# A change to a kernel

A Trainium2 kernel in raw Bass for eight cores. Each change is traced through the code before it is run; then its result is given, and at the end why.

## The inputs

From the reference program:

~~~python
kernel_name = 'mk_decoder_preln_d2_seqx_r8_3ff1eb'
~~~

The reference program's inputs, by name, type and shape, before any split over the cores:

~~~text
x: float32 [8, 128, 128]
ctx_1024: float32 [8, 128, 128]
L0_attn_Wq: float32 [128, 256]
L0_attn_Wk: float32 [128, 256]
L0_attn_Wv: float32 [128, 1024]
L0_attn_Wo: float32 [1024, 128]
L0_xattn_wq1: float32 [16, 8, 8]
L0_xattn_wk1: float32 [16, 8, 8]
L0_xattn_wq2: float32 [16, 8, 8]
L0_xattn_wk2: float32 [16, 8, 8]
L0_xattn_wv: float32 [16, 8, 8]
L0_xattn_wo: float32 [128, 128]
L0_xattn_gain: float32 []
L0_ffn_scores: float32 [512, 8]
L0_ffn_expert_weights: float32 [512, 2]
L0_ffn_expert_indices: int32 [512, 2]
L0_ffn_w1: float32 [8, 128, 512]
L0_ffn_w2: float32 [8, 512, 128]
L0_ffn_bias: float32 [128]
L1_attn_w_qkv: float32 [384, 128]
L1_attn_w_out: float32 [128, 128]
L1_attn_b_out: float32 [128]
L1_xattn_Wq_c: float32 [128, 128]
L1_xattn_bq_c: float32 [128]
L1_xattn_Wk_s: float32 [128, 128]
L1_xattn_bk_s: float32 [128]
L1_xattn_Wv_s: float32 [128, 128]
L1_xattn_bv_s: float32 [128]
L1_xattn_Wq_s: float32 [128, 128]
L1_xattn_bq_s: float32 [128]
L1_xattn_Wk_c: float32 [128, 128]
L1_xattn_bk_c: float32 [128]
L1_xattn_Wv_c: float32 [128, 128]
L1_xattn_bv_c: float32 [128]
L1_xattn_Wg: float32 [128, 256]
L1_xattn_bg: float32 [128]
L1_ffn_Wqkv: float32 [6, 128, 3072]
L1_ffn_q_scale: float32 [6, 64]
L1_ffn_k_scale: float32 [6, 64]
L1_ffn_Wo: float32 [6, 1024, 128]
L1_ffn_ln_g: float32 [6, 128]
L1_ffn_ln_b: float32 [6, 128]
L1_ffn_W1: float32 [6, 128, 682]
L1_ffn_b1: float32 [6, 682]
L1_ffn_W2: float32 [6, 341, 128]
L1_ffn_b2: float32 [6, 128]
~~~

## The kernel

This version passes the check below. Parts that the changes do not touch are left out, as marked.

~~~python
from contextlib import ExitStack
import numpy as np
import concourse.bass as bass
from concourse import mybir
P = 128
B, S, D = 8, 128, 128
H = 16
G = 4
NG = H // G
BANK = 512
BANKS = 8
HD_A, VD_A = 16, 64
HD_S = 8
# ... lines 14 to 16 left out
HD_F, WINDOW, DEPTH, INNER, DI = 64, 32, 6, 1024, 341
HALF = HD_F // 2
DH = D // 2
QC = INNER // P
# ... lines 21 to 24 left out
START_DUM = 2
# ... lines 26 to 32 stand in the diff
BF16 = mybir.dt.bfloat16
# ... lines 34 to 36 left out
AX = mybir.AxisListType.X
# ... lines 38 to 40 left out
LAST = after_attn(DEPTH - 1) + 1
def columns(*parts):
    at, first = {}, 0
# ... lines 44 to 47 left out
TAB, TAB_N = columns(("ident", P), ("own16", P // HD_A), ("own8", H), ("causalT", S), ("band", S), ("shift", P),
                     ("rot", 4 * HD_F), ("cos", HD_S), ("sin", HD_S))
# ... lines 50 to 52 left out
LVEC, LVEC_N = columns(("qk_scale", DEPTH * 4 * HD_F), ("b2", DEPTH * D))
# ... lines 54 to 56 left out
WC, WC_N = columns(("Wk_s", D), ("Wq_s", D), ("Wv_s", D), ("Wq_c", D), ("Wk_c", D), ("Wv_c", D), ("Wg", 2 * D),
# ... lines 58 to 61 left out
    first, n = at[name]
# ... lines 63 to 67 left out
def heads(ap, n):
    return ap.rearrange("p (h e) -> p h e", h=n)
class Core:
# ... lines 71 to 73 left out
        self.banks = ctx.enter_context(nc.psum_tensor("banks", [P, BANKS, BANK], F32))
        self.bank = [self.banks[:, i, :] for i in range(BANKS)]
# ... lines 76 to 83 left out
        self.y, self.yT = self.sb("y", [P, INNER]), self.sb("yT", [P, INNER])
# ... lines 85 to 94 left out
    def sb(self, name, shape, dt=F32):
        return self.ctx.enter_context(self.nc.sbuf_tensor(name, shape, dt))
# ... lines 97 to 102 left out
    def load_act_table(self, function):
        n = self.table_loads
        self.table_loads += 1
        self.nc.scalar.activation(self.table_scratch[:, n:n + 1], self.v[:, 0, VWF - 1:VWF], function)
    def keep_clock(self, bank, n):
        for _ in range(n):
# ... lines 109 to 111 left out
        self.core, self.nc = core, core.nc
# ... lines 113 to 154 left out
class SoftmaxHeads:
# ... lines 156 to 158 left out
        self.core, self.nc, self.scale = core, core.nc, float(HD_S) ** -0.5
        self.mx = [core.sb(f"{name}_row_max{i}", [P, G]) for i in range(self.RING)]
        self.dif = [core.sb(f"{name}_less_max{i}", [P, BANK]) for i in range(2)]
        sems = ("scores_ready", "max_done", "dif_done", "exp_done", "turned", "probT_done", "values_done")
        (self.scores_ready, self.max_done, self.dif_done, self.exp_done, self.turned, self.probT_done,
         self.values_done) = (core.sem(f"{name}_{n}") for n in sems)
    def scores(self, u):
        return self.core.bank[self.SCORE_BANKS[u % self.RING]]
# ... lines 167 to 184 left out
    def act_exp(self, act, u):
# ... lines 186 to 188 left out
        self.nc.scalar.activation(self.core.prob[u % NG][:, :], self.dif[u % 2][:, :], ACT.Exp,
                                  scale=self.scale).then_inc(self.exp_done, 1)
# ... lines 191 to 211 left out
        self.core = core
    def sync(self, sp):
        core, dram = self.core, self.core.dram
# ... lines 215 to 217 left out
        core, dram = self.core, self.core.dram
# ... lines 219 to 222 left out
        core, nc = self.core, self.core.nc
# ... lines 224 to 227 left out
        core, nc = self.core, self.core.nc
        pe.wait_ge(core.filled, 1)
        for _ in range(START_DUM):
            nc.tensor.matmul(core.bank[7][:, :], core.prob[0][:, 0:P], core.prob[0][:, :], start=True, stop=True)
    def scalar(self, act):
        core, nc = self.core, self.core.nc
# ... lines 234 to 236 left out
class Context:
    def __init__(self, core):
        self.core, self.nc = core, core.nc
# ... lines 240 to 248 left out
        self.k_stored, self.v_stored = core.sem("diff_k_stored"), core.sem("diff_v_stored")
# ... lines 250 to 258 left out
        nc, bank = self.nc, self.core.bank
# ... lines 260 to 263 left out
        nc, bank = self.nc, self.core.bank
# ... lines 265 to 272 left out
        nc, bank = self.nc, self.core.bank
# ... lines 274 to 276 left out
        nc, bank = self.nc, self.core.bank
# ... lines 278 to 282 left out
        nc, bank = self.nc, self.core.bank
# ... lines 284 to 289 left out
    def cross_scalar(self, act):
        nc, bank = self.nc, self.core.bank
        act.wait_ge(self.cross_proj, 1)
        act.wait_ge(self.wc_in, 16)
        for i, n in enumerate(("bk_s", "bq_s")):
            nc.scalar.activation(self.qk_s[:, i, :], bank[7][:, i * S:(i + 1) * S], ACT.Identity,
                                 bias=part(self.wc, WC, n)).then_inc(self.cross_stored, 1)
# ... lines 297 to 308 left out
        self.core, self.nc, self.ln, self.context = core, core.nc, ln, context
# ... lines 310 to 313 left out
        self.sq = at.dif
        self.rz = core.sb("taylor_rz", [P, 2, NG, G])
# ... lines 316 to 321 left out
        self.scores = [core.bank[4], core.bank[5]]
        self.out = [core.bank[6], core.bank[7]]
        self.half = [core.bank[2], core.bank[3]]
        self.TURNS = [(0, 4, 1), (4, 2, 2), (6, 2, 3)]
        self.ybank = [core.bank[2], core.bank[3], core.bank[4]]
# ... lines 327 to 336 left out
        nc, core = self.nc, self.core
# ... lines 338 to 341 left out
        for bank, n in ((1, "q"), (0, "k")):
# ... lines 343 to 350 left out
        def scores(g):
            if g == 0:
                pe.wait_ge(self.k_stored, 1)
            pe.wait_ge(self.qz_ready, g + 1)
            if g >= 2:
                pe.wait_ge(self.squared, g - 1)
            nc.tensor.matmul(self.scores[g % 2][:, :], self.kT[:, g * G * HD_A // P, :],
                             self.qz[:, g * G:(g + 1) * G, :], start=True, stop=True).then_inc(self.scores_ready, 1)
        def values(g):
            pe.wait_ge(self.v_stored, g // 2 + 1)
            pe.wait_ge(self.masked, g + 1)
            if g >= 2:
                pe.wait_ge(self.y_ready, g - 1)
            for j in range(G):
                last = nc.tensor.matmul(self.out[g % 2][:, j * VWF:(j + 1) * VWF],
                                        core.probT[g][:, j * S:(j + 1) * S], core.v[:, g * G + j, :], start=True,
                                        stop=True)
            last.then_inc(self.out_ready, 1)
        def turn_y(i):
            first, n, group = self.TURNS[i]
            pe.wait_ge(self.y_ready, group + 1)
            if i == 1:
                pe.wait_ge(self.context.v_stored, 1)
            for c in range(n):
                last = nc.tensor.transpose(self.ybank[i][:, c * S:(c + 1) * S],
                                           core.y[:, (first + c) * P:(first + c + 1) * P], core.table("ident"))
            last.then_inc(self.y_turned, 1)
        def output(i):
            first, n, _ = self.TURNS[i]
            pe.wait_ge(self.w_in["o"], 16)
            pe.wait_ge(self.yT_stored, i + 1)
            for c in range(first, first + n):
                last = nc.tensor.matmul(core.bank[0][:, 0:D], core.yT[:, c * P:(c + 1) * P],
                                        part(self.w, WT, "o")[:, c * D:(c + 1) * D], start=(c == 0),
                                        stop=(c == QC - 1))
            last.then_inc(self.o_ready, 1)
# ... lines 387 to 407 left out
        nc, core = self.nc, self.core
# ... lines 409 to 412 left out
        def store_v(i):
            act.wait_ge(core.filled, len(core.fills))
            act.wait_ge(self.v_proj, i + 1)
            nc.scalar.copy(core.v[:, 8 * i:8 * i + 8, 0:VD_A], heads(self.half[i][:, :], 8)).then_inc(
                self.v_stored, 1)
# ... lines 418 to 432 left out
        for i, (first, n, _) in enumerate(self.TURNS):
# ... lines 434 to 438 left out
        nc, core = self.nc, self.core
# ... lines 440 to 486 left out
        self.core, self.nc, self.ln, self.context = core, core.nc, ln, context
# ... lines 488 to 505 left out
        self.scores = [core.bank[i] for i in (4, 5, 0, 7)]
        self.ring = len(self.scores)
        self.mx, self.nb = ([core.sb(f"diff_{n}{i}", [P, G]) for i in range(self.ring)]
                            for n in ("row_max", "exp_bias"))
# ... lines 510 to 516 left out
        nc, core = self.nc, self.core
# ... lines 518 to 525 left out
        def scores(*units):
            for u in units:
                m, g = u % MAPS, u // MAPS
                pe.wait_ge(self.context.kz_ready, u + 1)
                if u >= self.ring:
                    pe.wait_ge(self.exp_done, u - self.ring + 1)
                nc.tensor.matmul(self.scores[u % self.ring][:, :], self.qT[:, m, :],
                                 self.context.kz[:, m, g * G:(g + 1) * G, :], start=True, stop=True).then_inc(
                    self.scores_ready, 1)
# ... lines 535 to 542 left out
        def values(g):
            if g == 0:
                pe.wait_ge(self.chain, 2)
            pe.wait_ge(self.probT_done, g + 1)
            for j in range(G):
                h = g * G + j
                last = nc.tensor.matmul(self.out[:, h * HD_S:(h + 1) * HD_S], core.probT[g][:, j * S:(j + 1) * S],
                                        core.vs[:, h, 0:HD_S], start=True, stop=True)
            last.then_inc(self.values_done, 1)
# ... lines 552 to 576 left out
        nc, core = self.nc, self.core
# ... lines 578 to 609 left out
        nc, core = self.nc, self.core
# ... lines 611 to 620 left out
        def maxima(*units):
            for u in units:
                i = u % self.ring
                dve.wait_ge(self.scores_ready, u + 1)
                nc.vector.tensor_reduce(self.mx[i][:, :], heads(self.scores[i][:, :], G), AX, ALU.max).then_inc(
                    self.nb_ready, 1)
                dve.wait_ge(self.nb_ready, 2 * u + 1)
                if u >= self.ring:
                    dve.wait_ge(self.exp_done, u - self.ring + 1)
                nc.vector.tensor_scalar(self.nb[i][:, :], self.mx[i][:, :], -self.SCALE, None, ALU.mult).then_inc(
                    self.nb_ready, 1)
# ... lines 632 to 677 left out
        self.core, self.nc, self.ln = core, core.nc, ln
# ... lines 679 to 719 left out
        nc, core = self.nc, self.core
# ... lines 721 to 745 left out
        nc, core = self.nc, self.core
# ... lines 747 to 754 left out
        nc, core = self.nc, self.core
# ... lines 756 to 767 left out
class Rope:
    DVE_KEYS = 2
    def __init__(self, core, ln, at, own_queries):
        self.core, self.nc, self.ln = core, core.nc, ln
# ... lines 772 to 777 left out
        self.rz, self.on = core.sb("rope_rz", [P, H]), core.sb("rope_o", [P, H, HD_S])
# ... lines 779 to 792 left out
    def own_keys(self, engine, g, keys):
        hs = slice(g * G, (g + 1) * G)
        return engine.tensor_tensor(self.kz[:, hs, :], over(keys[:, 0:S], G),
                                    along(self.core.table("own8")[:, hs], S), ALU.mult)
    def tensor(self, pe):
        nc, core, at = self.nc, self.core, self.at
# ... lines 799 to 813 left out
        def scores(g):
            if g < self.DVE_KEYS:
                pe.wait_ge(self.kz_ready, g + 1)
            else:
                pe.wait_ge(self.kz_late_ready, g - self.DVE_KEYS + 1)
            at.pe_scores(pe, g, self.qT[:, :], self.kz[:, g * G:(g + 1) * G, :])
        def values(g):
            if g == 0:
                pe.wait_ge(self.v_stored, 1)
            at.pe_values(pe, g, self.out[:, g * G * VWS:], g * G)
# ... lines 824 to 838 left out
    def scalar(self, act):
        nc, core, at = self.nc, self.core, self.at
# ... lines 841 to 843 left out
        nc.scalar.activation(core.vs[:, :, 0:HD_S], heads(core.bank[2][:, 0:D], H), ACT.Copy,
                             scale=self.ln.rstd[:, :]).then_inc(self.v_stored, 1)
# ... lines 846 to 857 left out
        nc, core, at = self.nc, self.core, self.at
# ... lines 859 to 892 left out
class Cross:
    def __init__(self, core, ln, context):
        self.core, self.nc, self.ln, self.context = core, core.nc, ln, context
# ... lines 896 to 901 left out
        self.rz = core.sb("cross_rz", [P, 2])
# ... lines 903 to 914 left out
        nc, core, bank = self.nc, self.core, self.core.bank
# ... lines 916 to 951 left out
    def scalar(self, act):
        nc, core, bank = self.nc, self.core, self.core.bank
        self.ln.act(act, CROSS - 1)
        for i, n in enumerate(("bq_c", "bk_c")):
            act.wait_ge(self.qk_proj, i + 1)
            nc.scalar.activation(self.qk_c[:, i, :], bank[1 - i][:, 0:S], ACT.Identity,
                                 bias=part(self.context.wc, WC, n)).then_inc(self.qk_stored, 1)
        act.wait_ge(self.nmax_done, 1)
        for m in range(2):
            nc.scalar.activation(self.p[:, m, :], bank[3][:, m * S:(m + 1) * S], ACT.Exp, bias=self.nmx[:, m:m + 1],
                                 scale=self.SCALE).then_inc(self.exp_done, 1)
# ... lines 963 to 968 left out
    def vector(self, dve):
        nc, core, bank = self.nc, self.core, self.core.bank
# ... lines 971 to 975 left out
        nc.vector.tensor_reduce(self.mx[:, :], heads(bank[3][:, 0:2 * S], 2), AX, ALU.max).then_inc(self.chain, 1)
# ... lines 977 to 979 left out
        dve.wait_ge(self.out_ready, 1)
        o3 = bank[5][:, :].rearrange("p (m c) -> p m c", m=2)
        nc.vector.reciprocal(self.rz[:, :], o3[:, :, D]).then_inc(self.chain, 1)
        dve.wait_ge(self.chain, 2)
        for m, n in enumerate(("bv_s", "bv_c")):
            nc.vector.scalar_tensor_tensor(self.att[:, m, :], o3[:, m, 0:D], self.rz[:, m:m + 1], core.vector(n),
                                           ALU.mult, ALU.add).then_inc(self.att_ready, 1)
# ... lines 987 to 990 left out
        nc.vector.tensor_tensor(core.x[:, :], core.x[:, :], self.att[:, 1, :], ALU.add).then_inc(self.chain, 1)
        dve.wait_ge(self.th_ready, 1)
        dve.wait_ge(self.chain, 3)
        nc.vector.scalar_tensor_tensor(self.gd[:, :], self.th[:, :], 1.0, self.df[:, :], ALU.add, ALU.mult).then_inc(
            self.chain, 1)
        dve.wait_ge(self.chain, 5)
        nc.vector.scalar_tensor_tensor(core.x[:, :], self.gd[:, :], 0.5, core.x[:, :], ALU.mult, ALU.add).then_inc(
            core.x_ready, 1)
# ... lines 999 to 1005 stand in the diff
        self.core, self.nc, self.ln = core, core.nc, ln
        self.w = [core.sb(f"w_local{i}", [P, WL_N]) for i in range(RING_L - 1)] + [moe_w[:, 0:WL_N]]
        work = diff_kz[:, :, :, :].rearrange("p m (i q) s -> p (m i) (q s)", q=G).rearrange(
            "p n (h e) -> p n h e", e=HD_F)
        self.rot = [core.sb(f"rot{i}", [P, 2, 2 * HD_F]) for i in range(2)]
        self.x0 = core.sb("x_before", [P, D])
        self.xsT = core.sb("xsT", [P, S])
        self.sq, self.t1 = [work[:, i] for i in range(NG)], [work[:, NG + i] for i in range(2)]
# ... lines 1014 to 1022 stand in the diff
        self.mx = [core.sb(f"row_max{i}", [P, G]) for i in range(2)]
        self.nb = [core.sb(f"exp_bias{i}", [P, G]) for i in range(2)]
        self.rz = [core.sb(f"rz{i}", [P, G]) for i in range(2)]
        self.xh = core.sb("ffn_x_hat", [P, D])
# ... lines 1027 to 1039 stand in the diff
         self.fxh_turned, self.xn_ready, self.x_summed, self.x_turned, self.x_late_ready, self.next_xT_ready,
# ... lines 1041 to 1044 left out
        bank = core.bank
        self.piece = [core.banks[:, 0:2, 0:G * HD_F]] + [
            bank[i][:, :].rearrange("p (k n) -> p k n", k=2) for i in (2, 3, 4)]
# ... lines 1048 to 1061 stand in the diff
        return part(self.w[l % RING_L], WL, name)
    def loaded(self, eng, l):
        eng.wait_ge(self.w_in[l % RING_L], 16 * (l // RING_L + 1))
    def sync(self, sp):
        for l in range(DEPTH):
            if l == RING_L - 1:
                sp.wait_ge(self.core.x_ready, EXPERT)
            elif l >= RING_L:
                sp.wait_ge(self.core.x_ready, after_attn(l - RING_L + 1))
            sp.dma_start(self.w[l % RING_L][:, :], self.core.dram["w_local"][l]).then_inc(self.w_in[l % RING_L], 16)
    def gpsimd(self, pool):
        nc, core = self.nc, self.core
        def rotation(l):
            if l >= 2:
                pool.wait_ge(self.t_ready, NG * (l - 1))
            first = LVEC["qk_scale"][0] + l * 4 * HD_F
# ... lines 1078 to 1098 stand in the diff
                                    ALU.mult).then_inc(self.kn_ready, 1)
        pool.wait_ge(core.lvec_in, 16)
        pool.wait_ge(core.tab_rest_in, 16)
        rotation(0)
# ... lines 1103 to 1124 stand in the diff
    def tensor(self, pe):
        pe.wait_ge(self.core.tab_rest_in, 16)
        for l in range(DEPTH):
            self.attention_tensor(pe, l)
            self.ffn_tensor(pe, l)
    def attention_tensor(self, pe, l):
        nc, core = self.nc, self.core
        ident, shift = core.table("ident"), core.table("shift")
        n0, p0, t0 = NG * l, self.NP * l, self.NT * l
# ... lines 1134 to 1143 left out
        def project_first(kind):
            cols = slice(kind * G * HD_F, (kind + 1) * G * HD_F)
            nc.tensor.matmul(self.piece[0][:, kind, :], self.xsT[:, :], self.wl(l, "qkv")[:, cols], start=True,
                             stop=True).then_inc(self.qk_proj, 1)
        def project(bank, k, done):
            nc.tensor.matmul(bank[:, :], self.xsT[:, :], self.wl(l, "qkv")[:, k * BANK:(k + 1) * BANK], start=True,
                             stop=True).then_inc(done, 1)
# ... lines 1151 to 1157 stand in the diff
            last.then_inc(self.q_turned, 1)
        def turn_k(g):
            if g >= 1:
                pe.wait_ge(self.k_stored, n0 + g)
            pe.wait_ge(self.kn_ready, n0 + g + 1)
            kn = self.kn[g % 2][:, :, :].rearrange("p h e -> p (h e)")
            for c in range(2):
                last = nc.tensor.transpose(self.turned_k[:, c * S:(c + 1) * S], kn[:, c * P:(c + 1) * P], ident)
            last.then_inc(self.k_turned, 1)
        def scores(k):
            first, n = self.PARTS[k]
# ... lines 1169 to 1178 stand in the diff
            pe.wait_ge(self.k_stored, n0 + g + 1)
            for h in range(0, n, 2):
                c = (first + h) % G // 2
                last = nc.tensor.matmul(self.scores[k][:, h * S:(h + 2) * S], self.qT[g % 2][:, c, :],
                                        self.kz[g % 2][:, c, :, :], start=False, stop=(h + 2 == n))
            last.then_inc(self.scores_ready, 1)
        def p_stored(k):
            if k in self.P_BY_DVE:
                pe.wait_ge(self.p_dve, len(self.P_BY_DVE) * l + self.P_BY_DVE.index(k) + 1)
            else:
                pe.wait_ge(self.p_act, len(self.P_BY_ACT) * l + self.P_BY_ACT.index(k) + 1)
        def turn_p(k):
            first, n = self.PARTS[k]
# ... lines 1192 to 1198 stand in the diff
                                           core.prob[h // G][:, h % G * S:(h % G + 1) * S], ident)
# ... lines 1200 to 1211 stand in the diff
                last = nc.tensor.matmul(self.out[k][:, (h - first) * VWF:(h - first + 1) * VWF],
                                        core.probT[h // G][:, h % G * S:(h % G + 1) * S], core.v[:, h, :], start=True,
                                        stop=True)
            last.then_inc(self.out_ready, 1)
        def turn_y(i):
# ... lines 1217 to 1289 stand in the diff
        ident, shift = core.table("ident"), core.table("shift")
# ... lines 1291 to 1294 left out
        if l + 1 < DEPTH:
# ... lines 1296 to 1309 left out
        if l + 1 < DEPTH:
# ... lines 1311 to 1320 left out
    def scalar(self, act):
        for l in range(DEPTH):
            self.attention_scalar(act, l)
            self.ffn_scalar(act, l)
    def attention_scalar(self, act, l):
# ... lines 1326 to 1332 stand in the diff
            act.wait_ge(self.next_xT_ready, l)
            nc.scalar.activation(self.xsT[0:DH, :], self.next_xT[0:DH, 0:S], ACT.Identity,
                                 bias=self.wl(l - 1, "b2")[0:DH, :]).then_inc(self.xsT_ready, 1)
        def square(g):
            act.wait_ge(self.qk_proj, self.halves_done(l, g))
            nc.scalar.square(self.sq[g][:, :, :], self.piece[g]).then_inc(self.sq_ready, 1)
        def square_first(kind):
# ... lines 1340 to 1348 stand in the diff
                self.v_stored, 1)
        def store_q(g):
            act.wait_ge(self.q_turned, n0 + g + 1)
            if g >= 2:
                act.wait_ge(self.scores_ready, p0 + g - 1)
            nc.scalar.copy(self.qT[g % 2][:, :, :], self.turned_q[:, 0:2 * S]).then_inc(self.q_stored, 1)
        def store_k(g):
            act.wait_ge(self.k_turned, n0 + g + 1)
            if g >= 2:
                act.wait_ge(self.scores_ready, p0 + g - 1)
            for j in range(2):
                rows = slice(j * HD_F, (j + 1) * HD_F)
                last = nc.scalar.copy(self.kz[g % 2][rows, :, j, :],
                                      self.turned_k[rows, 0:2 * S].rearrange("p (c s) -> p c s", c=2))
            last.then_inc(self.k_stored, 1)
        def exponent(k):
            first, n = self.PARTS[k]
            g = first // G
            act.wait_ge(self.nb_ready, p0 + k + 1)
# ... lines 1368 to 1375 stand in the diff
            at = first % G * S
            act.wait_ge(self.p_turned, p0 + k + 1)
            nc.scalar.copy(core.probT[first // G][:, at:at + n * S], self.turned_p(k)[:, 0:n * S]).then_inc(
                self.p_act, 1)
# ... lines 1380 to 1414 stand in the diff
    def ffn_scalar(self, act, l):
        nc, core = self.nc, self.core
        self.loaded(act, l)
        b1 = self.wl(l, "b1")
        for c in range(NF):
# ... lines 1420 to 1427 stand in the diff
        self.ln.dve_moments(dve, LOCAL_IN - 1, core.x[:, :])
# ... lines 1429 to 1432 left out
        for l in range(DEPTH):
            self.attention_vector(dve, l)
            self.ffn_vector(dve, l)
    def attention_vector(self, dve, l):
        nc, core = self.nc, self.core
        n0, p0 = NG * l, self.NP * l
        rot = self.rot[l % 2]
        def by_kind(ap):
            return ap.unsqueeze(2).to_broadcast([P, 2, G, ap.shape[2]])
# ... lines 1442 to 1447 stand in the diff
            t1 = self.t1[i][:, :, :].rearrange("p (k h) e -> p k h e", k=2)
# ... lines 1449 to 1455 stand in the diff
            ps = self.piece[g].rearrange("p k (h e) -> p k h e", h=G)
            t2 = self.t2[i][:, :, :].rearrange("p (k h) e -> p k h e", k=2)
            nc.vector.tensor_tensor(t2[:, :, :, 0:HALF], ps[:, :, :, HALF:], by_kind(rot[:, :, HD_F:HD_F + HALF]),
# ... lines 1459 to 1467 stand in the diff
            nc.vector.tensor_reduce(self.mx[k % 2][:, 0:n], heads(self.scores[k][:, 0:n * S], n), AX, ALU.max).then_inc(
                self.max_ready, 1)
        def exp_bias(k):
# ... lines 1471 to 1493 stand in the diff
        def store_p(k):
            first, n = self.PARTS[k]
            dve.wait_ge(self.p_turned, p0 + k + 1)
            nc.vector.tensor_copy(core.probT[first // G][:, 0:n * S], self.turned_p(k)[:, 0:n * S]).then_inc(
                self.p_dve, 1)
# ... lines 1499 to 1536 stand in the diff
        maxima(4)
        exp_bias(4)
# ... lines 1539 to 1545 stand in the diff
# ... lines 1546 to 1548 left out
        store_y(3)
# ... lines 1550 to 1552 left out
        for cols, done in ((slice(DH, D), self.x_late_ready), (slice(0, DH), core.x_ready)):
            nc.vector.tensor_tensor(core.x[:, cols], core.x[:, cols], self.o[:, cols], ALU.add).then_inc(done, 1)
    def ffn_vector(self, dve, l):
        nc, core = self.nc, self.core
        use = LOCAL_IN + l
# ... lines 1558 to 1574 left out
        first = LVEC["b2"][0] + l * D
# ... lines 1576 to 1594 left out
        core = self.core
# ... lines 1596 to 1598 left out
def decoder(nc, dram, out):
    with ExitStack() as ctx:
        core = Core(nc, ctx, dram)
# ... lines 1602 to 1608 left out
        with nc.Block() as block:
            @block.sync
            def _(sp):
# ... lines 1612 to 1625 left out
            def _(pe):
# ... lines 1627 to 1636 left out
            def _(act):
# ... lines 1638 to 1645 left out
            def _(dve):
# ... lines 1647 to 1653 left out
            def _(pool):
# ... lines 1655 to 1661 left out
def _tables():
# ... lines 1663 to 1672 left out
    scale = ((half + 0.4 * HD_F) / (1.4 * HD_F))[None, :] ** power[:, None]
    rot = np.concatenate([np.cos(f), np.cos(f), -np.sin(f), np.sin(f)], 1)
    scale = np.concatenate([scale] * 4, 1)
# ... lines 1676 to 1742 left out
~~~

## The check

Each version is built for the chip and then run in the instruction-level simulator with its race detector on. The run must end, and the outputs must be finite and agree with the reference within bounds. A version can fail by a data race, a semaphore race, a deadlock, NaN or inf, wrong values, a read of memory that it has not written, or a refusal by the build. The simulator fills memory that was never written with NaN and refuses most reads of bytes that still belong to an earlier tile. The race detector takes semaphore waits and drains, with what follows from them, as order. Queue order serves between TensorE's matmuls and transposes, except in the row-tile case below; on another engine it does not order a compute instruction's write after an earlier compute instruction's read, whatever the distance. It also counts as data races, when nothing orders them, two engines on one PSUM bank and 32-partition quadrant, reads included; two matmuls from different row tiles of one tiling mode into one bank and quadrant; and two Pool instructions in which different Q7 cores both read or both write the same 16 partitions, the cores being counted from each operand's start partition. A wait on an engine's compute instruction covers its earlier compute instructions. Most reads of SBUF or PSUM bytes last written under another tensor's name are refused, padding included.

## Change 1, to the kernel above

~~~diff
--- before.py
+++ after.py
@@ -26,7 +26,7 @@
 IN_DUM, ATTN_DUM, MOMENTS_DUM = 2, 2, 7
 QK_SCALE, MASKED = 8.0, -1e30
 LN_EPS = 1e-5
-NORM_FLOOR = 1e-12
+NORM_FLOOR2 = 1e-24
 VWF = HD_F + 1
 VWS = HD_S + 1
 F32 = mybir.dt.float32
@@ -999,7 +999,8 @@
 class Local:
     PARTS = [(0, 4), (4, 4), (8, 4), (12, 2), (14, 2)]
     NP = len(PARTS)
-    P_BY_DVE, P_BY_ACT = (0, 1, 2), (3, 4)
+    P_BY_DVE, P_BY_ACT = (0, 1, 2, 4), (3,)
+    Y_BY_DVE, Y_BY_ACT = (3,), (0, 1, 2)
     TURNS = [(0, 4, 1), (4, 2, 2), (6, 1, 3), (7, 1, 4)]
     NT = len(TURNS)
     def __init__(self, core, ln, moe_w, moe_h, diff_kz):
@@ -1014,9 +1015,8 @@
         self.t2 = [work[:, NG + 2 + i] for i in range(2)]
         self.sm = [core.sb(f"qk_rotated{i}", [P, 2 * G, HD_F]) for i in range(2)]
         self.kn = [core.sb(f"k_norm{i}", [P, G, HD_F]) for i in range(2)]
-        self.ssq, self.norm, self.normc = ([core.sb(f"{n}{i}", [P, 2 * G]) for i in range(NG)]
-                                           for n in ("ssq", "norm", "norm_floor"))
-        self.z = [core.sb(f"row_sums{i}", [P, G]) for i in range(NG)]
+        self.ssq, self.ssc, self.ln_ssq = ([core.sb(f"{n}{i}", [P, 2 * G]) for i in range(NG)]
+                                           for n in ("ssq", "ssq_floor", "ssq_log"))
         self.rn = [core.sb(f"rn{i}", [P, 2 * G]) for i in range(NG)]
         self.qT = [core.sb(f"qT{i}", [P, 2, S]) for i in range(2)]
         self.kz = [core.sb(f"own_kT{i}", [P, 2, 2, S]) for i in range(2)]
@@ -1027,13 +1027,13 @@
         self.xnT = core.sb("ffn_xnT", [P, S])
         self.gl, self.hT = (h[:, 0:NF, :] for h in moe_h)
         names = ("x0_kept", "rot_ready", "xs_ready", "xsT_ready", "qk_proj", "v_proj", "sq_ready",
-                 "t_ready", "ssq_ready", "norm_ready", "normc_ready", "rn_ready", "sm_ready", "kn_ready", "q_turned", "k_turned",
+                 "t_ready", "ssq_ready", "ssc_ready", "rn_ready", "smq_ready", "smk_ready", "kn_ready", "q_turned", "k_turned",
                  "q_stored", "k_stored", "v_stored", "scores_ready", "max_ready", "nb_ready", "exp_ready", "p_turned",
                  "p_act", "p_dve", "out_ready", "rz_ready", "y_ready", "y_turned", "yT_dve", "yT_act", "o_ready",
                  "fs_ready", "fxh_ready", "fxh_turned", "xn_ready", "x_summed", "x_turned", "x_late_ready",
                  "next_xT_ready", "xsT_low_ready", "gate_ready", "up_ready", "gelu_ready", "h_ready", "down_ready")
         (self.x0_kept, self.rot_ready, self.xs_ready, self.xsT_ready, self.qk_proj, self.v_proj, self.sq_ready,
-         self.t_ready, self.ssq_ready, self.norm_ready, self.normc_ready, self.rn_ready, self.sm_ready, self.kn_ready,
+         self.t_ready, self.ssq_ready, self.ssc_ready, self.rn_ready, self.smq_ready, self.smk_ready, self.kn_ready,
          self.q_turned, self.k_turned, self.q_stored, self.k_stored, self.v_stored, self.scores_ready, self.max_ready,
          self.nb_ready, self.exp_ready, self.p_turned, self.p_act, self.p_dve, self.out_ready, self.rz_ready,
          self.y_ready, self.y_turned, self.yT_dve, self.yT_act, self.o_ready, self.fs_ready, self.fxh_ready,
@@ -1048,14 +1048,14 @@
         self.piece_bank = bank[1:5]
         self.vbank = bank[5:7]
         self.turned_q, self.turned_k = bank[7], bank[0]
-        self.probT_bank = [bank[1], bank[2]]
-        self.scores = [bank[5], bank[6], bank[5], bank[6], bank[3]]
-        self.out = [bank[3], bank[4], bank[6], bank[4], bank[3]]
-        self.ybank = [bank[7], bank[0]]
+        self.probT_bank = [bank[1], bank[2], bank[1], bank[2][:, 0:2 * S], bank[2][:, 2 * S:]]
+        self.scores = [bank[5], bank[6], bank[5], bank[6][:, 0:2 * S], bank[6][:, 2 * S:]]
+        self.out = [bank[3], bank[4], bank[3], bank[4][:, G * VWF:], bank[3][:, G * VWF:]]
+        self.ybank = [bank[7], bank[0][:, 0:2 * S], bank[0][:, 2 * S:3 * S], bank[0][:, 3 * S:]]
         self.o, self.fs, self.down, self.next_xT = bank[5], bank[6], bank[6], bank[3]
         self.gate, self.up = (bank[1], bank[2], bank[4]), (bank[7], bank[0], bank[5])
     def turned_p(self, k):
-        return self.probT_bank[k % 2]
+        return self.probT_bank[k]
     def halves_done(self, l, g):
         return (NG + 1) * l + g + 2
     def wl(self, l, name):
@@ -1078,21 +1078,24 @@
             nc.gpsimd.tensor_tensor(self.rot[l % 2][:, :, :], core.table("rot").rearrange("p (k e) -> p k e", k=2),
                                     core.lvec[:, first:first + 4 * HD_F].rearrange("p (k e) -> p k e", k=2),
                                     ALU.mult).then_inc(self.rot_ready, 1)
-        def floor(n, g):
-            pool.wait_ge(self.norm_ready, n + 1)
-            nc.gpsimd.tensor_scalar(self.normc[g][:, :], self.norm[g][:, :], NORM_FLOOR, None, ALU.max).then_inc(
-                self.normc_ready, 1)
-        def sum_terms(n, g, kind):
-            i, hs = g % 2, slice(kind * G, (kind + 1) * G)
+        def sum_queries(n, g):
+            i = g % 2
             pool.wait_ge(self.t_ready, n + 1)
             if g >= 2:
-                pool.wait_ge(self.kn_ready if kind else self.q_turned, n - 1)
-            nc.gpsimd.tensor_tensor(self.sm[i][:, hs, :], self.t1[i][:, hs, :], self.t2[i][:, hs, :],
-                                    ALU.add).then_inc(self.sm_ready, 1)
+                pool.wait_ge(self.q_turned, n - 1)
+            nc.gpsimd.tensor_tensor(self.sm[i][:, 0:G, :], self.t1[i][:, 0:G, :], self.t2[i][:, 0:G, :],
+                                    ALU.add).then_inc(self.smq_ready, 1)
+        def sum_keys(n, g):
+            i = g % 2
+            pool.wait_ge(self.t_ready, n + 1)
+            if g >= 2:
+                pool.wait_ge(self.kn_ready, n - 1)
+            nc.gpsimd.tensor_tensor(self.sm[i][:, G:, :], self.t1[i][:, G:, :], self.t2[i][:, G:, :],
+                                    ALU.add).then_inc(self.smk_ready, 1)
         def keys_by_norm(n, g):
             i = g % 2
-            pool.wait_ge(self.sm_ready, 2 * n + 1)
-            pool.wait_ge(self.rn_ready, n + 1)
+            pool.wait_ge(self.smk_ready, n + 1)
+            pool.wait_ge(self.rn_ready, 2 * n + 2)
             if g >= 2:
                 pool.wait_ge(self.k_turned, n - 1)
             nc.gpsimd.tensor_tensor(self.kn[i][:, :, :], self.sm[i][:, G:, :], along(self.rn[g][:, G:], HD_F),
@@ -1103,22 +1106,18 @@
         self.ln.pool_rstd(pool, LOCAL_IN - 1)
         for l in range(DEPTH):
             n0 = NG * l
-            floor(n0, 0)
-            sum_terms(n0, 0, 1)
+            sum_keys(n0, 0)
+            sum_queries(n0, 0)
             keys_by_norm(n0, 0)
-            sum_terms(n0, 0, 0)
-            floor(n0 + 1, 1)
-            sum_terms(n0 + 1, 1, 1)
+            sum_queries(n0 + 1, 1)
+            sum_keys(n0 + 1, 1)
             keys_by_norm(n0 + 1, 1)
-            sum_terms(n0 + 1, 1, 0)
-            floor(n0 + 2, 2)
-            floor(n0 + 3, 3)
-            sum_terms(n0 + 2, 2, 1)
+            sum_queries(n0 + 2, 2)
+            sum_keys(n0 + 2, 2)
             keys_by_norm(n0 + 2, 2)
-            sum_terms(n0 + 2, 2, 0)
-            sum_terms(n0 + 3, 3, 1)
+            sum_queries(n0 + 3, 3)
+            sum_keys(n0 + 3, 3)
             keys_by_norm(n0 + 3, 3)
-            sum_terms(n0 + 3, 3, 0)
             if l + 1 < DEPTH:
                 rotation(l + 1)
             self.ln.pool_rstd(pool, LOCAL_IN + l)
@@ -1151,7 +1150,7 @@
         def turn_q(g):
             if g >= 1:
                 pe.wait_ge(self.q_stored, n0 + g)
-            pe.wait_ge(self.sm_ready, 2 * (n0 + g) + 2)
+            pe.wait_ge(self.smq_ready, n0 + g + 1)
             sm = self.sm[g % 2][:, :, :].rearrange("p h e -> p (h e)")
             for c in range(2):
                 last = nc.tensor.transpose(self.turned_q[:, c * S:(c + 1) * S], sm[:, c * P:(c + 1) * P], ident)
@@ -1169,10 +1168,8 @@
             g = first // G
             if k < 2:
                 pe.wait_ge(self.v_stored, 2 * l + k + 1)
-            elif k < 4:
-                pe.wait_ge(self.exp_ready, p0 + k - 1)
             else:
-                pe.wait_ge(self.y_ready, p0 + 1)
+                pe.wait_ge(self.exp_ready, p0 + (1 if k == 2 else 2))
             nc.tensor.matmul(self.scores[k][:, 0:n * S], core.identb[:, :], core.maskb[:, 0:n * S], start=True,
                              stop=False)
             pe.wait_ge(self.q_stored, n0 + g + 1)
@@ -1192,7 +1189,7 @@
             if k < 2:
                 pe.wait_ge(self.t_ready, n0 + k + 1)
             else:
-                p_stored(k - 2)
+                p_stored(0 if k == 2 else 1)
             pe.wait_ge(self.exp_ready, p0 + k + 1)
             for h in range(first, first + n):
                 last = nc.tensor.transpose(self.turned_p(k)[:, (h - first) * S:(h - first + 1) * S],
@@ -1200,12 +1197,10 @@
             last.then_inc(self.p_turned, 1)
         def values(k):
             first, n = self.PARTS[k]
-            if k < 2:
-                pe.wait_ge(self.t_ready, n0 + k + 3)
-            elif k == 3:
-                pe.wait_ge(self.y_ready, p0 + 2)
+            if k == 2:
+                pe.wait_ge(self.y_ready, p0 + 1)
             else:
-                pe.wait_ge(self.exp_ready, p0 + (4 if k == 2 else 5))
+                pe.wait_ge(self.t_ready, n0 + (3, 4, 0, 4, 3)[k])
             pe.wait_ge(self.v_stored, 2 * l + first // 8 + 1)
             p_stored(k)
             for h in range(first, first + n):
@@ -1217,73 +1212,68 @@
             first, n, part = self.TURNS[i]
             if i == 0:
                 pe.wait_ge(self.q_stored, n0 + NG)
-            elif i == 1:
+            else:
                 pe.wait_ge(self.k_stored, n0 + NG)
-            elif i == 2:
-                pe.wait_ge(self.yT_dve, 2 * l + 1)
-            else:
-                pe.wait_ge(self.yT_act, 2 * l + 1)
             pe.wait_ge(self.y_ready, p0 + part + 1)
             for c in range(n):
-                last = nc.tensor.transpose(self.ybank[i % 2][:, c * S:(c + 1) * S],
+                last = nc.tensor.transpose(self.ybank[i][:, c * S:(c + 1) * S],
                                            core.y[:, (first + c) * P:(first + c + 1) * P], ident)
             last.then_inc(self.y_turned, 1)
-        def output(*chunks):
-            for c in chunks:
-                if c == 0:
-                    pe.wait_ge(self.exp_ready, p0 + 3)
-                    pe.wait_ge(self.yT_dve, 2 * l + 1)
-                elif c == self.TURNS[1][0]:
-                    pe.wait_ge(self.yT_act, 2 * l + 1)
-                elif c == self.TURNS[2][0]:
-                    pe.wait_ge(self.yT_act, 2 * l + 2)
-                elif c == self.TURNS[3][0]:
-                    pe.wait_ge(self.yT_dve, 2 * l + 2)
+        def y_stored(i):
+            if i in self.Y_BY_DVE:
+                pe.wait_ge(self.yT_dve, len(self.Y_BY_DVE) * l + self.Y_BY_DVE.index(i) + 1)
+            else:
+                pe.wait_ge(self.yT_act, len(self.Y_BY_ACT) * l + self.Y_BY_ACT.index(i) + 1)
+        def output(i):
+            first, n, _ = self.TURNS[i]
+            if i == 0:
+                pe.wait_ge(self.exp_ready, p0 + 3)
+            y_stored(i)
+            for c in range(first, first + n):
                 last = nc.tensor.matmul(self.o[:, 0:D], core.yT[:, c * P:(c + 1) * P],
                                         self.wl(l, "o")[:, c * D:(c + 1) * D], start=(c == 0), stop=(c == QC - 1))
-            if chunks[-1] == QC - 1:
+            if i == self.NT - 1:
                 last.then_inc(self.o_ready, 1)
         project_first(1)
         project_first(0)
         project(self.piece_bank[1], 1, self.qk_proj)
-        project(self.piece_bank[2], 2, self.qk_proj)
         project(self.vbank[0], NG, self.v_proj)
-        project(self.piece_bank[3], 3, self.qk_proj)
         if l > 0:
             pe.wait_ge(self.x_summed, 2 * l)
         project(self.vbank[1], NG + 1, self.v_proj)
+        project(self.piece_bank[2], 2, self.qk_proj)
+        turn_q(0)
         turn_k(0)
-        turn_q(0)
+        project(self.piece_bank[3], 3, self.qk_proj)
+        turn_q(1)
         scores(0)
         turn_k(1)
-        turn_q(1)
+        turn_q(2)
         scores(1)
+        turn_k(2)
         turn_p(0)
-        turn_k(2)
-        turn_q(2)
+        turn_q(3)
+        scores(2)
+        turn_k(3)
         values(0)
-        scores(2)
         turn_p(1)
-        turn_k(3)
-        turn_q(3)
         scores(3)
         scores(4)
         values(1)
         turn_p(2)
+        turn_p(3)
         turn_y(0)
+        turn_p(4)
         values(2)
-        turn_p(3)
-        turn_p(4)
-        output(0, 1)
         values(3)
         values(4)
         turn_y(1)
+        output(0)
         turn_y(2)
-        output(2, 3)
         turn_y(3)
-        output(4, 5)
-        output(6)
-        output(7)
+        output(1)
+        output(2)
+        output(3)
         core.keep_clock(1, ATTN_DUM)
     def ffn_tensor(self, pe, l):
         nc, core = self.nc, self.core
@@ -1326,7 +1316,6 @@
         nc, core = self.nc, self.core
         n0, p0, t0 = NG * l, self.NP * l, self.NT * l
         if l == 0:
-            core.load_act_table(ACT.Sqrt)
             act.wait_ge(self.xs_ready, 1)
             nc.scalar.copy(self.xsT[:, :], core.bank[0][:, 0:S]).then_inc(self.xsT_ready, 1)
         else:
@@ -1340,9 +1329,12 @@
             act.wait_ge(self.qk_proj, self.halves_done(l, 0) - kind)
             nc.scalar.square(self.sq[0][:, kind * G:(kind + 1) * G, :], self.piece[0][:, kind, :]).then_inc(
                 self.sq_ready, 1)
-        def norm(g):
-            act.wait_ge(self.ssq_ready, n0 + g + 1)
-            nc.scalar.activation(self.norm[g][:, :], self.ssq[g][:, :], ACT.Sqrt).then_inc(self.norm_ready, 1)
+        def inverse_norm(g):
+            n = n0 + g
+            act.wait_ge(self.ssc_ready, n + 1)
+            nc.scalar.activation(self.ln_ssq[g][:, :], self.ssc[g][:, :], ACT.Ln).then_inc(self.rn_ready, 1)
+            act.wait_ge(self.rn_ready, 2 * n + 1)
+            nc.scalar.activation(self.rn[g][:, :], self.ln_ssq[g][:, :], ACT.Exp, scale=-0.5).then_inc(self.rn_ready, 1)
         def store_v(i):
             act.wait_ge(self.v_proj, 2 * l + i + 1)
             nc.scalar.copy(core.v[:, 8 * i:8 * i + 8, 0:HD_F], heads(self.vbank[i][:, :], 8)).then_inc(
@@ -1368,8 +1360,7 @@
             for j in range(n):
                 h = first % G + j
                 last = nc.scalar.activation(core.prob[g][:, h * S:(h + 1) * S], self.scores[k][:, j * S:(j + 1) * S],
-                                            ACT.Exp, bias=self.nb[k % 2][:, j:j + 1], scale=self.rn[g][:, h:h + 1],
-                                            accum_out=self.z[g][:, h:h + 1])
+                                            ACT.Exp, bias=self.nb[k % 2][:, j:j + 1], scale=self.rn[g][:, h:h + 1])
             last.then_inc(self.exp_ready, 1)
         def store_p(k):
             first, n = self.PARTS[k]
@@ -1380,35 +1371,35 @@
         def store_y(i):
             first, n, _ = self.TURNS[i]
             act.wait_ge(self.y_turned, t0 + i + 1)
-            nc.scalar.copy(core.yT[:, first * P:(first + n) * P], self.ybank[i % 2][:, 0:n * S]).then_inc(
+            nc.scalar.copy(core.yT[:, first * P:(first + n) * P], self.ybank[i][:, 0:n * S]).then_inc(
                 self.yT_act, 1)
         square_first(1)
         square_first(0)
+        core.load_act_table(ACT.Ln)
         square(1)
-        norm(0)
+        store_v(0)
+        inverse_norm(0)
+        store_v(1)
         square(2)
-        norm(1)
+        store_q(0)
+        store_k(0)
+        inverse_norm(1)
+        store_q(1)
+        inverse_norm(2)
         square(3)
-        store_v(0)
-        norm(2)
-        store_k(0)
-        store_q(0)
-        norm(3)
-        core.load_act_table(ACT.Exp)
-        store_v(1)
         store_k(1)
-        store_q(1)
         exponent(0)
+        store_q(2)
         store_k(2)
-        store_q(2)
+        inverse_norm(3)
+        store_q(3)
         exponent(1)
         store_k(3)
-        store_q(3)
         exponent(2)
         exponent(3)
         exponent(4)
         store_p(3)
-        store_p(4)
+        store_y(0)
         store_y(1)
         store_y(2)
         core.load_act_table(ACT.Gelu)
@@ -1420,8 +1411,6 @@
             act.wait_ge(self.gate_ready, NF * l + c + 1)
             nc.scalar.activation(self.gl[0:FCH[c], c, :], self.gate[c][0:FCH[c], 0:S], ACT.Gelu,
                                  bias=b1[0:FCH[c], NF + c:NF + c + 1]).then_inc(self.gelu_ready, 1)
-        if l + 1 < DEPTH:
-            core.load_act_table(ACT.Sqrt)
     def vector(self, dve):
         nc, core = self.nc, self.core
         dve.wait_ge(core.x_ready, LOCAL_IN - 1)
@@ -1442,6 +1431,14 @@
         def square_sums(g):
             dve.wait_ge(self.sq_ready, self.halves_done(l, g))
             nc.vector.tensor_reduce(self.ssq[g][:, :], self.sq[g][:, :, :], AX, ALU.add).then_inc(self.ssq_ready, 1)
+        def floor(g):
+            dve.wait_ge(self.ssq_ready, self.halves_done(l, g))
+            nc.vector.tensor_scalar(self.ssc[g][:, :], self.ssq[g][:, :], NORM_FLOOR2, None, ALU.max).then_inc(
+                self.ssc_ready, 1)
+        def square_sums_first(kind):
+            hs = slice(kind * G, (kind + 1) * G)
+            dve.wait_ge(self.sq_ready, self.halves_done(l, 0) - kind)
+            nc.vector.tensor_reduce(self.ssq[0][:, hs], self.sq[0][:, hs, :], AX, ALU.add).then_inc(self.ssq_ready, 1)
         def cos_terms(g):
             n, i = n0 + g, g % 2
             ps = self.piece[g].rearrange("p k (h e) -> p k h e", h=G)
@@ -1449,7 +1446,8 @@
             dve.wait_ge(self.sq_ready, self.halves_done(l, g))
             dve.wait_ge(self.rot_ready, l + 1)
             if g >= 2:
-                dve.wait_ge(self.sm_ready, 2 * (n - 1))
+                dve.wait_ge(self.smq_ready, n - 1)
+                dve.wait_ge(self.smk_ready, n - 1)
             nc.vector.tensor_tensor(t1, ps, by_kind(rot[:, :, 0:HD_F]), ALU.mult)
         def sin_terms(g):
             i = g % 2
@@ -1459,9 +1457,6 @@
                                     ALU.mult)
             nc.vector.tensor_tensor(t2[:, :, :, HALF:], ps[:, :, :, 0:HALF], by_kind(rot[:, :, HD_F + HALF:]),
                                     ALU.mult).then_inc(self.t_ready, 1)
-        def by_norm(g):
-            dve.wait_ge(self.normc_ready, n0 + g + 1)
-            nc.vector.reciprocal(self.rn[g][:, :], self.normc[g][:, :]).then_inc(self.rn_ready, 1)
         def maxima(k):
             n = self.PARTS[k][1]
             dve.wait_ge(self.scores_ready, p0 + k + 1)
@@ -1471,23 +1466,22 @@
             first, n = self.PARTS[k]
             g, hs = first // G, slice(first % G, first % G + n)
             dve.wait_ge(self.max_ready, p0 + k + 1)
-            dve.wait_ge(self.rn_ready, n0 + g + 1)
+            dve.wait_ge(self.rn_ready, 2 * (n0 + g) + 2)
             if k >= 2:
                 dve.wait_ge(self.exp_ready, p0 + k - 1)
             nc.vector.scalar_tensor_tensor(self.nb[k % 2][:, 0:n], self.mx[k % 2][:, 0:n], -1.0, self.rn[g][:, hs],
                                            ALU.mult, ALU.mult).then_inc(self.nb_ready, 1)
         def invert(k):
             first, n = self.PARTS[k]
-            dve.wait_ge(self.exp_ready, p0 + k + 1)
+            dve.wait_ge(self.out_ready, p0 + k + 1)
             if k >= 2:
                 dve.wait_ge(self.y_ready, p0 + k - 1)
-            nc.vector.reciprocal(self.rz[k % 2][:, 0:n], self.z[first // G][:, first % G:first % G + n]).then_inc(
+            nc.vector.reciprocal(self.rz[k % 2][:, 0:n], heads(self.out[k][:, 0:n * VWF], n)[:, :, HD_F]).then_inc(
                 self.rz_ready, 1)
         def normalise(k):
             first, n = self.PARTS[k]
             i = k % 2
             o3 = heads(self.out[k][:, 0:n * VWF], n)
-            dve.wait_ge(self.out_ready, p0 + k + 1)
             dve.wait_ge(self.rz_ready, p0 + k + 1)
             nc.vector.tensor_tensor(heads(core.y[:, first * HD_F:(first + n) * HD_F], n), o3[:, :, 0:HD_F],
                                     along(self.rz[i][:, 0:n], HD_F), ALU.mult).then_inc(self.y_ready, 1)
@@ -1499,38 +1493,39 @@
         def store_y(i):
             first, n, _ = self.TURNS[i]
             dve.wait_ge(self.y_turned, self.NT * l + i + 1)
-            nc.vector.tensor_copy(core.yT[:, first * P:(first + n) * P], self.ybank[i % 2][:, 0:n * S]).then_inc(
+            nc.vector.tensor_copy(core.yT[:, first * P:(first + n) * P], self.ybank[i][:, 0:n * S]).then_inc(
                 self.yT_dve, 1)
         if l > 0:
             dve.wait_ge(self.next_xT_ready, l)
             nc.vector.tensor_scalar(self.xsT[DH:D, 1:S], self.next_xT[DH:D, 0:S - 1], self.wl(l - 1, "b2")[DH:D, :],
                                     None, ALU.add).then_inc(self.xsT_low_ready, 1)
             self.ffn_add(dve, l - 1).then_inc(self.x_summed, 1)
-        square_sums(0)
+        square_sums_first(1)
         cos_terms(0)
         sin_terms(0)
-        by_norm(0)
-        square_sums(1)
-        square_sums(2)
+        square_sums_first(0)
+        floor(0)
         cos_terms(1)
         sin_terms(1)
-        by_norm(1)
-        square_sums(3)
+        square_sums(1)
+        floor(1)
+        square_sums(2)
         cos_terms(2)
+        floor(2)
         sin_terms(2)
-        by_norm(2)
         maxima(0)
         exp_bias(0)
-        by_norm(3)
         cos_terms(3)
         sin_terms(3)
+        square_sums(3)
+        floor(3)
         maxima(1)
         exp_bias(1)
         store_p(0)
+        maxima(2)
+        exp_bias(2)
         invert(0)
         normalise(0)
-        maxima(2)
-        exp_bias(2)
         store_p(1)
         maxima(3)
         exp_bias(3)
@@ -1539,7 +1534,7 @@
         invert(1)
         normalise(1)
         store_p(2)
-        store_y(0)
+        store_p(4)
         invert(2)
         normalise(2)
         invert(3)
~~~

### Trace

1. The hunks in order.
- Constants: `NORM_FLOOR` becomes `NORM_FLOOR2 = 1e-24`.
- `P_BY_DVE` becomes (0, 1, 2, 4) and `P_BY_ACT` (3,). `Y_BY_DVE` and `Y_BY_ACT` are new.
- Buffers: `ssc` and `ln_ssq` replace `norm`, `normc` and `z`.
- Semaphores: `ssc_ready`, `smq_ready` and `smk_ready` replace three.
- PSUM map: `probT_bank` puts parts 3 and 4 in the halves of bank 2. `scores` puts parts 3 and 4 in the halves of bank 6. `out` puts part 3 in bank 4 and parts 2 and 4 in bank 3. `ybank` puts turns 1 to 3 in bank 0.
- Pool: `floor` leaves; the key and query sums are counted apart; the order changes.
- PE: waits in `turn_q`, `scores`, `turn_p`, `values`, `turn_y` and `output`, and the issue order.
- ACT: `Ln` then `Exp` replaces `Sqrt`; accumulator outputs leave; the order changes.
- DVE: `floor` and `square_sums_first` are new, `by_norm` leaves, and `invert` reads the row sum from `self.out[k]`.

2. Norm counts. `ssq_ready` rises five times a layer: two halves of group 0, then groups 1 to 3. `floor(g)` waits on `halves_done(l, g)` = 5l+g+2. That is 2, 3, 4, 5 in layer 0 and 27 for l=5, g=0, each with its sum issued earlier on DVE. `rn_ready` rises twice a group, so 2n+2 means that `Exp` is done. `Exp` reads `ln_ssq` after `act.wait_ge(self.rn_ready, 2 * n + 1)`. The counts agree.

3. Is a new buffer read before it is written? `ssc` is written by `floor` before `ssc_ready`, `ln_ssq` by `Ln`, and `rn` by `Exp` before `exp_bias` and `keys_by_norm`. The exponent's scale read of `rn` follows `nb_ready`, which follows the DVE wait on `rn_ready`. The inputs to `Ln` are at least 1e-24, so positive. Nothing unwritten appears.

4. Pool rings. `cos_terms(2)` waits `smq_ready` and `smk_ready` at n0+1, so both sums of group 0 have read `t1[0]` and `t2[0]`. `cos_terms(3)` waits n0+2. `sum_queries(2)` waits `q_turned` n0+1, and `sum_keys(2)` waits `kn_ready` n0+1. `keys_by_norm` waits for its own `smk_ready`, so the Q7 cores are ordered too.

5. Does the new order deadlock? `turn_k(0)` needs `inverse_norm(0)`, which needs `floor(0)`, which needs the first projections and squares. ACT's `square(2)` needs `piece_bank[2]`, projected before `turn_q(0)`. `square(3)` needs `piece_bank[3]`, projected after `turn_k(0)`; ACT has issued `store_k(0)` by then. `inverse_norm(3)` needs DVE `floor(3)`, after `exp_bias(0)`, which needs `scores(0)`; PE reaches that with `store_q(0)` and `store_k(0)` done. `values(0)` needs `store_p(0)`, issued after `exp_bias(1)`. `store_p(4)` on DVE needs `turn_p(4)`, behind `turn_y(0)`, which needs y_ready p0+2 from `normalise(1)`, earlier on DVE. No cycle is found in these chains.

6. Early bank reuse. `turn_k(0)` writes bank 0 after `kn_ready` n0+1, hence after t_ready n0+1 and all reads of `piece[0]`. `scores(2)` overwrites bank 5 after exp_ready p0+1, which follows both `maxima(0)` and `exponent(0)`. `values(0)` in bank 3 waits t_ready n0+3, after group 2's reads. These are ordered.

7. Bank 6, shared by scores parts 3 and 4. Both calls wait `pe.wait_ge(self.exp_ready, p0 + (1 if k == 2 else 2))`, that is p0+2 for k=3 and for k=4. The remaining waits, q_stored and k_stored at n0+4, are the same in both. PE therefore goes from `scores(3)` directly to `scores(4)`. The last matmul of `scores(3)` raises `scores_ready` to p0+4. DVE's `maxima(3)` waits exactly `self.scores_ready, p0 + k + 1` = p0+4, then reads bank 6 columns 0:256. Meanwhile `scores(4)` writes bank 6 columns 256:512 on the same 128 partitions.

8. Could something order step 7's pair? In layer 0 the values are scores_ready 4, and exp_ready 2 for PE. `scores(4)` waits for nothing that follows `maxima(3)`: exp_ready p0+2 comes from `exponent(1)`, whose bias was made by `exp_bias(1)`, before `maxima(3)` on DVE. In the other direction `maxima(3)` waits p0+4, not p0+5. DVE's preceding `store_p(1)` waits p_turned p0+2, from `turn_p(1)`, before `scores(3)`. So the PE write and the DVE read are unordered. The old map had part 4 in bank 3 and part 3 in bank 6, so this sharing is new. The Trainium skill's PSUM page says that two engines on one bank and quadrant collide even at disjoint columns.

9. Same bank, next pair. `exponent(3)` on ACT waits nb_ready p0+4, from `exp_bias(3)`, and reads bank 6. DVE goes on from `exp_bias(3)` to `maxima(4)`, which waits scores_ready p0+5 and also reads bank 6. Neither waits for the other, and reads against reads count.

10. Bank 4: `values(3)` against `normalise(1)`. Is this the same fault? PE issues `turn_y(0)` earlier, and it waits `y_ready` at p0+part+1 = p0+2, which is `normalise(1)`. DVE's reads of part 1 are finished, so that pair is ordered.

11. Bank 3: `values(2)` raises out_ready to p0+3, and `invert(2)` then reads bank 3. `values(4)` writes bank 3 from column 260. Its waits are t_ready n0+3, v_stored and p_dve 4l+4, from `store_p(4)`, which DVE issues before `invert(2)`. Another unordered pair. Width is not at issue: 2 * 65 = 130 columns fit in the 252 left.

12. Bank 2: `turn_p(3)` raises p_turned to p0+4 and ACT `store_p(3)` reads the first half. `turn_p(4)` then writes the second half after exp_ready p0+5, issued on ACT before `store_p(3)`. Unordered as well. In bank 0, `turn_y(2)` waits only y_ready p0+4 besides k_stored, and ACT `store_y(1)` may still be reading the bank.

13. Weighing. The data values and the counts hold together, and the disjoint halves make the sums right numerically. The halves were treated as separate places, while conflicts go by bank and quadrant. The earliest such pair is in layer 0: `scores(4)` on PE against `maxima(3)` on DVE in bank 6, followed by the pairs in banks 2, 3 and 0. No wait closes it on any schedule, so the race detector is expected to report a PSUM bank conflict.

Verdict before the run: it fails with a data race (chance of passing: 3 in 100).

### Result

The version failed with a data race.

~~~text
PsumBankConflict: PSUM bank conflict (core 0): DVE READ(banks) and the earlier PE WRITE(banks) both use PSUM bank 6, partitions 0-31, and nothing orders them: the earlier instruction is PE instruction #348 and engine DVE is only synchronized with PE instructions through #346.
Prior Instruction I-597 :  PE Matmult wait:S[k_stored]>=4 out=[dt.float32@banks_set+3328:[[4096, 128], [1, 256]]] in=[dt.float32@own_kT1_set+256:[[512, 128], [1, 256]], dt.float32@qT1_set+128:[[256, 128], [1, 128]]] start_tensor_calc=False stop_tensor_calc=True tile_size=(128, 128) tile_position=(0, 0)  update:S[scores_ready]++1
Current Instruction I-2718 : DVE TensorReduce wait:S[scores_ready]>=4 out=[dt.float32@row_max1_set:[[4, 128], [1, 2]]] in=[dt.float32@banks_set+3072:[[4096, 128], [128, 2], [1, 128]]] op=AluOpType.max axis=AxisListType.X  update:S[max_ready]++1
~~~

## Trying a fix

Steps 7 and 8 found it: PE #348 is `scores(4)`'s first bank 6 write, DVE's `maxima(3)` is synchronized through #346. Steps 9, 11 and 12 list its siblings. Separately, DVE `store_p(4)` writes columns 0:256 of `core.probT[3]`; its heads belong at 256:512.

~~~diff
--- before.py
+++ after.py
@@ -1170,5 +1170,5 @@
                 pe.wait_ge(self.v_stored, 2 * l + k + 1)
             else:
-                pe.wait_ge(self.exp_ready, p0 + (1 if k == 2 else 2))
+                pe.wait_ge(self.exp_ready, p0 + (1, 2, 4)[k - 2])
             nc.tensor.matmul(self.scores[k][:, 0:n * S], core.identb[:, :], core.maskb[:, 0:n * S], start=True,
                              stop=False)
@@ -1190,5 +1190,5 @@
                 pe.wait_ge(self.t_ready, n0 + k + 1)
             else:
-                p_stored(0 if k == 2 else 1)
+                p_stored((0, 1, 3)[k - 2])
             pe.wait_ge(self.exp_ready, p0 + k + 1)
             for h in range(first, first + n):
@@ -1198,8 +1198,8 @@
         def values(k):
             first, n = self.PARTS[k]
-            if k == 2:
-                pe.wait_ge(self.y_ready, p0 + 1)
+            if k in (2, 4):
+                pe.wait_ge(self.y_ready, p0 + k - 1)
             else:
-                pe.wait_ge(self.t_ready, n0 + (3, 4, 0, 4, 3)[k])
+                pe.wait_ge(self.t_ready, n0 + (3, 4, 0, 4)[k])
             pe.wait_ge(self.v_stored, 2 * l + first // 8 + 1)
             p_stored(k)
@@ -1215,4 +1215,6 @@
             else:
                 pe.wait_ge(self.k_stored, n0 + NG)
+            if i >= 2:
+                y_stored(i - 1)
             pe.wait_ge(self.y_ready, p0 + part + 1)
             for c in range(n):
@@ -1489,5 +1491,6 @@
             first, n = self.PARTS[k]
             dve.wait_ge(self.p_turned, p0 + k + 1)
-            nc.vector.tensor_copy(core.probT[first // G][:, 0:n * S], self.turned_p(k)[:, 0:n * S]).then_inc(
+            at = first % G * S
+            nc.vector.tensor_copy(core.probT[first // G][:, at:at + n * S], self.turned_p(k)[:, 0:n * S]).then_inc(
                 self.p_dve, 1)
         def store_y(i):
~~~

Each later write into a shared bank now waits for the earlier half's readers: `exponent(3)` in bank 6, `store_p(3)` in bank 2, `normalise(2)` in bank 3, `store_y(1)` and `store_y(2)` in bank 0. The awaited instructions need only work that PE issued earlier, so no cycle appears. The column offset restores the values of parts 3 and 4. What remains is a conflict or order resting on left-out lines, which weighs moderately. Chance of passing: 87 in 100.

The patched version passed the check.

The pass bears out the bank waits together with the column offset; no hunk was tested alone, and the patched version was not run on a chip. It cures the fault. It gives up overlap: `scores(4)` waits for `exponent(3)` and holds `values(1)` and `turn_p(2)` behind it; issuing it after `turn_p(2)` would free them, which was not tried. The try's "first bank 6 write" is wrong: #348 updates `scores_ready`, so it is the last matmul of `scores(4)`.

## Why change 1 failed

Conflicts go by PSUM bank and 32-partition quadrant, reads included. Both the message and the Trainium skill's PSUM page support that.

Before the change, part 4 had its scores in `bank[3]`, behind a wait for `y_ready` at p0+1, so `normalise(0)` had finished there while part 3 was in bank 6.

The code holds a second fault, which the first run ended too early to show. A copy that moves to another engine must keep its column offset. ACT's `store_p` writes from `at`, but the failing version's DVE `store_p` always began at column 0. With part 4 on DVE, it would write into part 3's columns of `core.probT[3]`, in no order with ACT's `store_p(3)`, and leave 256:512 without the new values.

On a chip the bank fault does harm when the accesses overlap. The same page measures a TensorE write against a VectorE read raising an error, disjoint columns included, and says that colliding readers mostly get wrong data. This kernel was not run on a chip.

The trace in hindsight. Steps 7 and 8 decided it and hold. The pairs in steps 9, 11 and 12 were not reached by the first run.

In the patched version `scores(4)` waits `exp_ready` p0+4, which also orders `maxima(4)` after `exponent(3)`. `values(4)` waits `y_ready` p0+3, `turn_p(4)` waits `p_stored(3)`, and `turn_y(2)` and `turn_y(3)` wait for the preceding `y_stored`.

Step 13's claim that the data values hold together misses DVE's `store_p(4)`: the change to `P_BY_DVE` sends part 4 through a copy that has no column offset. Step 5's search for a cycle covered only some chains; the patched version ran to its end.

To carry over. When a change packs two units into halves of one PSUM bank, look for a wait that keeps the second unit's TensorE write after every ScalarE and VectorE read of the first, or one that holds those reads until both writes are done, with reads by different engines ordered too. Disjoint columns do not separate engines in one bank and quadrant. When a unit moves to another engine's copy routine, check that the routine also takes its column offset.
